# A change to a kernel

A Trainium2 kernel in raw Bass. Each change is traced through the code before it is run; then its result is given, and at the end why.

## The inputs

From the reference program:

~~~python
kernel_name = 'mk_lm_tower_d1_tok_ids1024_r4_bf1a18'
~~~

The reference program's inputs, by name, type and shape:

~~~text
x: int32 [4, 1024]
L0_tok_emb_table: float32 [50257, 256]
L0_attn_norm1_w: float32 [256]
L0_attn_norm1_b: float32 [256]
L0_attn_wq: float32 [256, 256]
L0_attn_bq: float32 [256]
L0_attn_wk: float32 [256, 256]
L0_attn_bk: float32 [256]
L0_attn_wv: float32 [256, 256]
L0_attn_bv: float32 [256]
L0_attn_wg: float32 [256, 256]
L0_attn_bg: float32 [256]
L0_attn_wo: float32 [256, 256]
L0_attn_bo: float32 [256]
L0_attn_gn_w: float32 [256]
L0_attn_gn_b: float32 [256]
L0_attn_norm2_w: float32 [256]
L0_attn_norm2_b: float32 [256]
L0_attn_w_in: float32 [256, 1364]
L0_attn_b_in: float32 [1364]
L0_attn_w_out: float32 [682, 256]
L0_attn_b_out: float32 [256]
L0_ffn_gate_w: float32 [256, 32]
L0_ffn_gate_b: float32 [32]
L0_ffn_w1: float32 [32, 256, 1024]
L0_ffn_b1: float32 [32, 1024]
L0_ffn_w2: float32 [32, 1024, 256]
L0_ffn_b2: float32 [32, 256]
~~~

## The kernel

This version passes the check below. Parts that the changes do not touch are left out, as marked.

~~~python
import concourse.bass as bass
from concourse import mybir
from contextlib import ExitStack
import numpy as np
f32 = mybir.dt.float32
f32r = mybir.dt.float32r
bf16 = mybir.dt.bfloat16
i32 = mybir.dt.int32
u32 = mybir.dt.uint32
ALU = mybir.AluOpType
ACT = mybir.ActivationFunctionType
AX = mybir.AxisListType
P = 128
B, S, D = 4, 1024, 256
T = B * S
KD = D // P
H, HD = 16, 16
J = 4
GT = J * P
G = T // GT
HID = 682
NH = -(-HID // P)
HW = [min(P, HID - n * P) for n in range(NH)]
E, F, C = 32, 1024, 308
MF = F // P
SP_ = 104
SJ = 3
CP = SP_ * SJ
ROW = D + 2
EPS = 1e-5
DUMP = CP
V_N1W, V_N1B, V_BQ, V_BK, V_BG, V_GNW, V_GNB, V_N2W, V_N2B = range(0, 18, 2)
V_BU = 18
V_BGL = V_BU + NH
V_ALL = V_BGL + NH
K_PE = 0
K_Q = K_PE + 8 * D
K_K = K_Q + KD * P
K_BD = K_K + KD * P
K_CAUSAL = K_BD + KD * P
K_ID = K_CAUSAL + P
K_STRICT = K_ID + P
K_IOTA = K_STRICT + P
K_TOK = K_IOTA + E
K_PAR = K_TOK + 8
K_ALL = K_PAR + 4
# ... lines 47 to 70 left out
def build(nc, idx, emb, consts, empty, vecs, rows, wq, wk, wv, wg, wo, w_in, w_out, gate_w, gate_b, w1, b1, w2, b2,
          out, xe):
    ctx = ExitStack()
    with ctx:
        place = [ctx]
        def sb(name, shape, dt=f32):
            return place[-1].enter_context(nc.sbuf_tensor(name, shape, dt))
        def sem(name):
            return ctx.enter_context(nc.semaphore(name))
# ... lines 80 to 83 left out
        B1 = sb("B1", [P, E, MF])
        B2 = sb("B2", [P, E, KD])
        W1 = sb("W1", [P, KD, F])
        W2 = sb("W2", [P, MF, D])
# ... lines 88 to 93 left out
        ones = sb("ones", [P, P], bf16)
        half = sb("half", [P, 64])
        euler = sb("euler", [P, J])
# ... lines 97 to 104 left out
        idxg = sb("idxg", [P, J], i32)
# ... lines 106 to 114 left out
        vz = sb("vz", [P, J, H * 4 * HD])
# ... lines 116 to 135 left out
        oacc = sb("oacc", [P, E], bf16)
# ... lines 137 to 163 left out
        bank = [ctx.enter_context(nc.psum_tensor(f"bank{n}", [P, 512], f32)) for n in range(8)]
        in_small, in_w, in_ffn, in_moe, in_empty = (sem(n) for n in ("in_small", "in_w", "in_ffn", "in_moe", "in_empty"))
        consts_set = sem("consts_set")
        strict_set = sem("strict_set")
        passed = sem("passed")
        slots_empty = sem("slots_empty")
        idx_in, emb_landed = sem("idx_in"), sem("emb_landed")
        h_set, stats_h, ve_h_set, va_h_set, r1_set, r2_set, a_set, an_set, abo_set = (
            sem(n) for n in ("h_set", "stats_h", "ve_h_set", "va_h_set", "r1_set", "r2_set", "a_set", "an_set", "abo_set"))
        xT_full, xT_taken = sem("xT_full"), sem("xT_taken")
        qk_full, qk_taken = sem("qk_full"), sem("qk_taken")
        gate_full, gate_taken = sem("gate_full"), sem("gate_taken")
        v_full, v_taken = sem("v_full"), sem("v_taken")
# ... lines 177 to 180 left out
        ret_full, ret_taken = sem("ret_full"), sem("ret_taken")
# ... lines 182 to 187 left out
        u_full, u_taken, g_full, prod_set = sem("u_full"), sem("u_taken"), sem("g_full"), sem("prod_set")
# ... lines 189 to 199 left out
        w1_in, w2_in = sem("w1_in"), sem("w2_in")
        w1h_set, w1l_set = sem("w1h_set"), sem("w1l_set")
        w2h_set, w2l_set = sem("w2h_set"), sem("w2l_set")
        meta_set = sem("meta_set")
        heh_set, hel_set = sem("heh_set"), sem("hel_set")
# ... lines 205 to 207 left out
        y_full, y_taken = sem("y_full"), sem("y_taken")
        yt_full, yt_taken = sem("yt_full"), sem("yt_taken")
        added = sem("added")
        block = ctx.enter_context(nc.Block())
        def wait(eng, s, n):
            if isinstance(n, int) and n <= 0:
                return
            eng.wait_ge(s, n)
        def wait_apart(eng, s, n):
            wait(eng, s, n)
            if not isinstance(n, int):
                eng.sem_inc(passed, 1)
        def own_columns(j, g, n):
            whole = vz[:, j, g * 256:g * 256 + 16]
            return bass.AP(whole.tensor, whole.offset, [list(whole.ap[0]), [256, n], [4 * HD + HD, 4], [1, HD]])
        def steps(eng, step):
            step(0, 0, True, False, True, 0)
            with eng.Fori(0, (G - 2) // 2) as i:
                for r in range(2):
                    step(i * 2 + (1 + r), (1 + r) % 2, True, True, True, i + r)
            step(G - 1, 1, True, True, False, G // 2 - 1)
            step(G, 0, False, True, False, G // 2)
        def experts(eng, part):
            part(0, 0, True, False, 1)
            part(1, 1, False, False, 1)
            with eng.Fori(0, (E - 4) // 2) as i:
                for r in range(2):
                    part(i * 2 + (2 + r), r, False, False, i + 2)
            part(E - 2, 0, False, False, E // 2)
            part(E - 1, 1, False, True, E // 2)
        @block.sync
        def _(sp):
            sp.dma_start(const[:, :], consts).then_inc(in_small, 16)
            sp.dma_start(vec[:, :], vecs).then_inc(in_small, 16)
            sp.dma_start(row[:, :, :], rows.partition_broadcast(P)).then_inc(in_small, 16)
            sp.dma_start(gb[:, :], gate_b.partition_broadcast(P)).then_inc(in_small, 16)
            sp.dma_start(Gw[:, :, :], gate_w.rearrange("(k p) n -> p k n", p=P)).then_inc(in_small, 16)
            for dst, src in ((Wq, wq), (Wk, wk), (Wg, wg), (Wv, wv), (Wo, wo)):
                sp.dma_start(dst[:, :, :], src.rearrange("(k p) n -> p k n", p=P)).then_inc(in_w, 16)
            sp.dma_start(Win[:, :, :], w_in.rearrange("(k p) n -> p k n", p=P)).then_inc(in_ffn, 16)
            full = HID // P
            sp.dma_start(Wout[:, 0:full, :], w_out[0:full * P, :].rearrange("(k p) n -> p k n", p=P)).then_inc(in_ffn, 16)
            sp.dma_start(Wout[0:HID - full * P, full, :], w_out[full * P:HID, :]).then_inc(in_ffn, 16)
            sp.dma_start(emptyrow, empty.rearrange("p j n -> p (j n)")).then_inc(in_empty, 16)
            sp.wait_ge(in_empty, 16)
            sp.dma_start(xe.rearrange("(e p j) n -> p e (j n)", e=E, p=SP_),
                         emptyrow.unsqueeze(1).to_broadcast([SP_, E, SJ * ROW])).then_inc(slots_empty, 16)
            sp.dma_start(out[T:T + DUMP, :].rearrange("(p j) d -> p (j d)", p=SP_), emptyrow[:, 0:SJ * D]).then_inc(slots_empty, 16)
            sp.dma_start(B1[:, :, :], b1).then_inc(in_moe, 16)
            sp.dma_start(B2[:, :, :], b2).then_inc(in_moe, 16)
            sp.dma_start(W1[:, :, :], w1[0]).then_inc(w1_in, 16)
            sp.dma_start(W2[:, :, :], w2[0]).then_inc(w2_in, 16)
            out_g = out[0:T, :].rearrange("(g j p) d -> g p j d", j=J, p=P)
            def step(s, par, first, second, ahead, seq):
                if second:
                    wait(sp, hf_set, 2 * s)
                    sp.dma_start(out_g[s - 1], hf[:, :, :]).then_inc(out_done, 16)
            steps(sp, step)
            sp.wait_ge(scattered, 16 * 2 * J * G)
            xe_e = xe.rearrange("(e p j) n -> e p j n", e=E, p=SP_)
            def part(e, b, first, last, n):
                if first:
                    sp.dma_start(xr[0][:, :, :], xe_e[0]).then_inc(xr_in[0], 16)
                if last:
                    return
                if not first:
                    wait(sp, xeT_full, KD * e)
                    wait(sp, meta_set, e)
                sp.dma_start(xr[1 - b][:, :, :], xe_e[e + 1]).then_inc(xr_in[1 - b], 16)
                wait(sp, w1l_set, KD * (e + 1))
                sp.dma_start(W1[:, :, :], w1[e + 1]).then_inc(w1_in, 16)
                wait(sp, w2l_set, KD * (e + 1))
                sp.dma_start(W2[:, :, :], w2[e + 1]).then_inc(w2_in, 16)
            experts(sp, part)
            sp.wait_ge(out_done, 16 * G)
        @block.gpsimd
        def _(pool):
            pool.memset(half[:, :], -0.5).then_inc(consts_set, 1)
            pool.memset(euler[:, :], float(np.e)).then_inc(consts_set, 1)
            pool.memset(ones[:, :], 1.0).then_inc(consts_set, 1)
            pool.memset(oacc[:, :], 0.0).then_inc(consts_set, 1)
            pool.memset(vz[:, :, :], 0.0).then_inc(consts_set, 1)
            pool.wait_ge(consts_set, 5)
            pool.wait_ge(in_small, 16 * 5)
            def gather(g):
                wait_apart(pool, h_set, g)
                pool.dma_start(idxg[:, :], idx[g]).then_inc(idx_in, 16)
                wait_apart(pool, idx_in, 16 * (g + 1))
                for j in range(J):
                    pool.indirect_dma_start(emb_in[:, j, :], None, emb,
                                            bass.IndirectOffsetOnAxis(ap=idxg[:, j:j + 1], axis=0)).then_inc(emb_landed, 16)
            def head(g, par):
                wait_apart(pool, emb_landed, 16 * J * (g + 1))
                pool.tensor_tensor(hres[par][:, :, :], emb_in[:, :, :], pe_tab[:, J * par:J * par + J, :],
                                   ALU.add).then_inc(h_set, 1)
            def head_roots(g, par):
                wait_apart(pool, stats_h, g + 1)
                pool.tensor_scalar(ve_h, mv_h[:, :, 1], EPS, None, ALU.add).then_inc(ve_h_set, 1)
                wait_apart(pool, ve_h_set, g + 1)
                pool.tensor_tensor(r1, ve_h, half[:, 0:J], ALU.pow).then_inc(r1_set, 1)
                wait_apart(pool, r1_set, g + 1)
                pool.tensor_tensor(va_h, r1, r1, ALU.mult).then_inc(va_h_set, 1)
                wait_apart(pool, va_h_set, 3 * g + 1)
                pool.tensor_tensor(va_h, va_h, mv_h[:, :, 1], ALU.mult).then_inc(va_h_set, 1)
                wait_apart(pool, va_h_set, 3 * g + 2)
                pool.tensor_scalar(va_h, va_h, EPS, None, ALU.add).then_inc(va_h_set, 1)
                wait_apart(pool, va_h_set, 3 * g + 3)
                pool.tensor_tensor(r2, va_h, half[:, 0:J], ALU.pow).then_inc(r2_set, 1)
            def a_plus_bo(g, par):
                wait_apart(pool, an_set, g + 1)
                pool.tensor_tensor(a[par][:, :, :], a[par][:, :, :],
                                   row[:, 1, :].unsqueeze(1).to_broadcast([P, J, D]), ALU.add).then_inc(abo_set, 1)
            gather(0)
            head(0, 0)
            head_roots(0, 0)
            a_plus_bo(0, 0)
            def step(s, par, first, second, ahead, seq):
                p = s - 1
                if ahead:
                    gather(s + 1)
                if second:
                    wait_apart(pool, wo_taken, 2 * s)
                    wait_apart(pool, out_done, 16 * p)
                    wait_apart(pool, xt_set, p)
                    pool.tensor_tensor(hf[:, :, :], hres[1 - par][:, :, :], a[1 - par][:, :, :], ALU.add).then_inc(hx_add, 1)
                    wait_apart(pool, hx_add, s)
                    pool.tensor_tensor(hf[:, :, :], hf[:, :, :], row[:, 2, :].unsqueeze(1).to_broadcast([P, J, D]),
                                       ALU.add).then_inc(hx_set, 1)
                if ahead:
                    head(s + 1, 1 - par)
                    head_roots(s + 1, 1 - par)
                if first:
                    for n in range(2):
                        if n == 1 and ahead:
                            a_plus_bo(s + 1, 1 - par)
                        wait_apart(pool, gvar_set, 2 * s + n + 1)
                        gv = gvar[:, 32 * n:32 * n + 32]
                        pool.tensor_scalar(gv, gv, 1.0 / HD, EPS, ALU.mult, ALU.add).then_inc(gve_set, 1)
                        wait_apart(pool, gve_set, 2 * s + n + 1)
                        pool.tensor_tensor(grst[:, 32 * n:32 * n + 32], gv, half[:, 0:32], ALU.pow).then_inc(grst_set, 1)
                if second:
                    wait_apart(pool, stats_3, s)
                    pool.tensor_scalar(ve_3, mv_3[:, :, 1], EPS, None, ALU.add).then_inc(ve_3_set, 1)
                    wait_apart(pool, ve_3_set, s)
                    pool.tensor_tensor(r_3, ve_3, half[:, 0:J], ALU.pow).then_inc(r_3_set, 1)
                    wait_apart(pool, dl_set, s)
                    pool.tensor_tensor(ed, euler[:, :], dl, ALU.pow).then_inc(ed_set, 1)
                if first:
                    wait_apart(pool, stats_2, s + 1)
                    pool.tensor_scalar(ve_2, mv_2[:, :, 1], EPS, None, ALU.add).then_inc(ve_2_set, 1)
                    wait_apart(pool, ve_2_set, s + 1)
                    pool.tensor_tensor(r_2, ve_2, half[:, 0:J], ALU.pow).then_inc(r_2_set, 1)
                if second:
                    pool.wait_ge(slots_empty, 32)
                    wait_apart(pool, slot_set, s)
                    wait_apart(pool, wt_set, s)
                    for j in range(J):
                        for k in range(2):
                            pool.indirect_dma_start(
                                xe, bass.IndirectOffsetOnAxis(ap=slot[:, 2 * j + k:2 * j + k + 1], axis=0),
                                pl[:, j, k, :], None, bounds_check=E * CP - 1, oob_is_err=False).then_inc(scattered, 16)
            steps(pool, step)
            def part(e, b, first, last, n):
                if first:
                    pool.wait_ge(out_done, 16 * G)
                wait_apart(pool, xr_in[b], 16 * n)
                wait_apart(pool, added, 16 * SJ * e)
                pool.tensor_copy(meta[b][:, :, :], xr[b][:, :, D:ROW]).then_inc(meta_set, 1)
                wait_apart(pool, meta_set, e + 1)
                wait_apart(pool, yt_taken, SJ * (e + 1))
                for j in range(SJ):
                    pool.indirect_dma_start(
                        out, bass.IndirectOffsetOnAxis(ap=meta[b][:, j, 0:1].bitcast(i32), axis=0),
                        yw[:, j, :], None, compute_op=ALU.add).then_inc(added, 16)
            experts(pool, part)
            pool.wait_ge(added, 16 * SJ * E)
        @block.scalar
        def _(act):
            act.wait_ge(in_small, 16 * 5)
            def vcol(n):
                return vec[:, n:n + 1]
            def normed(g, par):
                wait(act, a_set, g + 1)
                wait(act, r2_set, g + 1)
                for j in range(J):
                    last = act.activation(an[:, j, :], a[par][:, j, :], ACT.Copy, scale=r2[:, j:j + 1])
                last.then_inc(an_set, 1)
            def xT(g):
                for k in range(KD):
                    wait(act, xT_full, KD * g + k + 1)
                    act.activation(xnT[:, k, :], bank[6 + k][:, :], ACT.Identity,
                                   scale=vcol(V_N1W + k), bias=vcol(V_N1B + k)).then_inc(xT_taken, 1)
            normed(0, 0)
            xT(0)
            def step(s, par, first, second, ahead, seq):
                p = s - 1
                def u(j):
                    if not second:
                        return
                    wait(act, u_full, NH * p + j + 1)
                    wait(act, prod_set, NH * p + max(j - 1, 0))
                    w = HW[j]
                    act.activation(su[0:w, j % 2, :], bank[4][0:w, :], ACT.Silu,
                                   bias=vec[0:w, V_BU + j:V_BU + j + 1]).then_inc(u_taken, 1)
                def take_ret(c):
                    if not first:
                        return
                    wait(act, ret_full, J * s + c + 1)
                    if c == 0:
                        wait(act, gn_set, 2 * s)
                    act.activation(ret[:, c, :], bank[6][:, 0:D], ACT.Copy).then_inc(ret_taken, 1)
                def squares(n):
                    if not first:
                        return
                    wait(act, xc_set, 2 * s + n + 1)
                    wait(act, gvar_set, 2 * s + n)
                    act.activation(sq[:, :, :], ret[:, 2 * n:2 * n + 2, :], ACT.Square).then_inc(sq_set, 1)
# ... lines 425 to 444 left out
                take_ret(0)
                u(2)
                take_ret(1)
                u(3)
                squares(0)
                take_ret(2)
                u(4)
                take_ret(3)
                if ahead:
                    normed(s + 1, 1 - par)
                u(5)
                squares(1)
                if first:
                    for m in range(KD):
                        wait(act, gnT_full, KD * s + m + 1)
                        act.activation(gnT[:, m, :], bank[m][:, :], ACT.Identity,
                                       scale=vcol(V_GNW + m), bias=vcol(V_GNB + m)).then_inc(gnT_taken, 1)
                if second:
# ... lines 463 to 467 left out
            steps(act, step)
            act.wait_ge(in_moe, 32)
            def part(e, b, first, last, n):
                def xe_high(e):
                    for k in range(KD):
                        wait(act, xeT_full, KD * e + k + 1)
                        act.activation(xeh[:, k, :], bank[4 + k][:, 0:CP], ACT.Copy).then_inc(xeh_set, 1)
                def w1_high(e):
                    wait(act, w1_in, 16 * (e + 1))
                    wait(act, h1_full, MF * e)
                    for k in range(KD):
                        act.activation(W1h[:, k, :], W1[:, k, :], ACT.Copy).then_inc(w1h_set, 1)
                def w2_high(e, k):
                    if k == 0:
                        wait(act, w2_in, 16 * (e + 1))
                        wait(act, y_full, KD * e)
                    act.activation(W2h[:, 4 * k:4 * k + 4, :], W2[:, 4 * k:4 * k + 4, :], ACT.Copy).then_inc(w2h_set, 1)
                def weighted(e, b):
                    wait(act, added, 16 * SJ * e)
                    wait(act, meta_set, e + 1)
                    for j in range(SJ):
                        wait(act, yt_full, SJ * e + max(j + 1, 2))
                        act.activation(yw[:, j, :], bank[4 + j // 2][0:SP_, (j % 2) * D:(j % 2 + 1) * D], ACT.Copy,
                                       scale=meta[b][:, j, 1:2]).then_inc(yt_taken, 1)
                if first:
                    xe_high(0)
                    w1_high(0)
                for m in range(MF):
                    wait(act, h1_full, MF * e + m + 1)
                    wait(act, hel_set, MF * e + m - 1 if m > 1 or not first else 0)
                    act.activation(he[:, m % 2, :], bank[m % 4][:, 0:CP], ACT.Gelu,
                                   bias=B1_col(e, m)).then_inc(h1_taken, 1)
                    if m == 1 or m == 3:
                        w2_high(e, m // 2)
                    if m == 5 and not first:
                        weighted(e - 1, 1 - b)
                if not last:
                    xe_high(e + 1)
                    w1_high(e + 1)
                else:
                    weighted(e, b)
            def B1_col(e, m):
                return B1[:, :, :].rearrange("p e m -> p (e m)")[:, bass.ds(e * MF + m, 1)]
            experts(act, part)
        @block.vector
        def _(dve):
            dve.wait_ge(in_small, 16 * 5)
            dve.tensor_copy(strict[:, :], const[:, K_STRICT:K_IOTA]).then_inc(strict_set, 1)
            dve.tensor_copy(tokf[:, :], tok0).then_inc(strict_set, 1)
            dve.wait_ge(consts_set, 5)
            def stats(x, st, mv, done, n_bn):
                for j in range(J):
                    last = dve.bn_stats(st[:, j, :], x[:, j, :])
                last.then_inc(bn, 1)
                wait_apart(dve, bn, n_bn)
                for j in range(J):
                    last = dve.bn_aggr(mv[:, j, :], st[:, j, :])
                last.then_inc(done, 1)
            def bn_count(s, first, second, ahead, which):
                n = 1 + (3 * s - 1 if not (isinstance(s, int) and s == 0) else 0)
                if isinstance(s, int) and s == G:
                    n = 1 + 3 * s - 2
                order = [ahead, second, first]
                return n + sum(order[:which + 1])
            def head_stats(g, par, n_bn):
                wait(dve, h_set, g + 1)
                stats(hres[par], st_h, mv_h, stats_h, n_bn)
            def head_norm(g, par):
                wait(dve, r1_set, g + 1)
                wait(dve, hx_add, g - 1)
# ... lines 538 to 543 left out
            def step(s, par, first, second, ahead, seq):
                p = s - 1
                def glu(j):
                    if not second:
                        return
                    w = HW[j]
                    wait(dve, g_full, NH * p + j + 1)
                    wait(dve, u_taken, NH * p + j + 1)
                    dve.scalar_tensor_tensor(prodT[0:w, j, :], bank[5][0:w, :], vec[0:w, V_BGL + j:V_BGL + j + 1],
                                             su[0:w, j % 2, :], ALU.add, ALU.mult).then_inc(prod_set, 1)
# ... lines 554 to 560 left out
                def next_state(c):
                    if not first:
                        return
                    wait(dve, kv_full, J * s + c + 1)
                    if par == 0 and c == 0:
                        dve.tensor_tensor(state[:, :], bank[7][:, 0:D], bd_tab, ALU.mult).then_inc(state_set, 1)
                        return
                    dve.tensor_tensor(stmp[:, :], bank[7][:, 0:D], state[:, :], ALU.add).then_inc(kv_added, 1)
                    dve.wait_ge(kv_added, seq * 7 + (4 * par + c))
                    dve.tensor_tensor(state[:, :], stmp[:, :], bd_tab, ALU.mult).then_inc(state_set, 1)
                def gn_mean(n):
                    if not first:
                        return
                    r4 = ret[:, 2 * n:2 * n + 2, :].rearrange("p j (h d) -> p (j h) d", h=H)
                    gs = gsum[:, 32 * n:32 * n + 32]
                    wait(dve, ret_taken, J * s + 2 * n + 2)
                    dve.tensor_reduce(gs, r4, AX.X, ALU.add).then_inc(gsum_set, 1)
                    wait(dve, gsum_set, 2 * s + n + 1)
                    dve.scalar_tensor_tensor(r4, gs.unsqueeze(2).to_broadcast([P, 32, HD]), -1.0 / HD, r4,
                                             ALU.mult, ALU.add).then_inc(xc_set, 1)
                def gn_var(n):
                    if not first:
                        return
                    wait(dve, sq_set, 2 * s + n + 1)
                    if n == 0:
                        wait(dve, grst_set, 2 * s)
                    dve.tensor_reduce(gvar[:, 32 * n:32 * n + 32],
                                      sq[:, :, :].rearrange("p j (h d) -> p (j h) d", h=H), AX.X, ALU.add).then_inc(gvar_set, 1)
# ... lines 589 to 613 left out
                next_state(1)
                mask(2)
                glu(3)
                gn_mean(0)
                next_state(2)
                mask(3)
                glu(4)
                gn_var(0)
                next_state(3)
                if ahead:
                    head_norm(s + 1, 1 - par)
                glu(5)
                gn_mean(1)
                gn_var(1)
                if second:
                    wait(dve, hx_set, s)
                    for i in range(2):
                        wait(dve, o_full, 2 * p + i + 1)
                        dve.tensor_tensor(hf[:, 2 * i:2 * i + 2, :], bank[4 + i][:, :].rearrange("p (j d) -> p j d", j=2),
                                          hf[:, 2 * i:2 * i + 2, :], ALU.add).then_inc(hf_set, 1)
# ... lines 634 to 650 left out
                if first:
                    for m in range(KD):
                        wait(dve, gnT_taken, KD * s + m + 1)
                        dve.tensor_tensor(gnT[:, m, :], gnT[:, m, :], gateT[:, m, :], ALU.mult).then_inc(gg_set, 1)
                def residual(i):
                    if not first:
                        return
                    wait(dve, abo_set, s + 1)
                    wait(dve, wo_full, 2 * s + i + 1)
                    dve.tensor_tensor(a[par][:, 2 * i:2 * i + 2, :], bank[2 + i][:, :].rearrange("p (j d) -> p j d", j=2),
                                      a[par][:, 2 * i:2 * i + 2, :], ALU.add).then_inc(wo_taken, 1)
                residual(0)
                if second:
                    wait(dve, lg_full, s)
                    dve.tensor_tensor(lgs[:, :, :], bank[4][:, 0:J * E].rearrange("p (j e) -> p j e", j=J),
                                      gb[:, :].unsqueeze(1).to_broadcast([P, J, E]), ALU.add).then_inc(lg_taken, 1)
                    wait_apart(dve, lg_taken, s)
                    for j in range(J):
# ... lines 669 to 678 left out
                    dve.tensor_tensor(oh[:, :, :], iota.unsqueeze(1).to_broadcast([P, J * 2, E]),
                                      idf[:, :, :].rearrange("p j k -> p (j k)").unsqueeze(2).to_broadcast([P, J * 2, E]),
                                      ALU.is_equal).then_inc(oh_set, 1)
                    wait(dve, oh_set, s)
                    o4 = oh[:, :, :].rearrange("p (j k) e -> p j k e", k=2)
                    dve.tensor_tensor(osum[:, :, :], o4[:, :, 0, :], o4[:, :, 1, :], ALU.add).then_inc(osum_set, 1)
                residual(1)
                if first:
                    wait(dve, wo_taken, 2 * s + 2)
                    stats(a[par], st_2, mv_2, stats_2, bn_count(s, first, second, ahead, 2))
                if second:
                    wait(dve, ed_set, s)
                    dve.tensor_scalar(den, ed, 1.0, None, ALU.add).then_inc(route, 1)
                    dve.wait_ge(route, 7 * p + 2)
                    dve.reciprocal(wt1, den).then_inc(route, 1)
# ... lines 694 to 706 left out
                    dve.wait_ge(route, 7 * p + 5)
                    dve.tensor_tensor(oacc[:, :], oacc[:, :], osg[:, :], ALU.add).then_inc(oacc_set, 1)
                    dve.scalar_tensor_tensor(slf, idf[:, :, :].rearrange("p j k -> p (j k)"), float(CP), pos,
                                             ALU.mult, ALU.add).then_inc(route, 1)
                    dve.tensor_scalar(over, pos, float(C), 1e6, ALU.is_ge, ALU.mult).then_inc(route, 1)
                    dve.wait_ge(route, 7 * p + 7)
                    dve.tensor_tensor(slot[:, :], slf, over, ALU.add).then_inc(slot_set, 1)
# ... lines 714 to 720 left out
            def part(e, b, first, last, n):
                def xe_low(e):
                    for k in range(KD):
                        wait(dve, xeh_set, KD * e + k + 1)
                        dve.tensor_tensor(xel[:, k, :], bank[4 + k][:, 0:CP], xeh[:, k, :].bitcast(f32),
                                          ALU.subtract).then_inc(xel_set, 1)
                def w1_low(e):
                    for k in range(KD):
                        wait(dve, w1h_set, KD * e + k + 1)
                        dve.tensor_tensor(W1l[:, k, :], W1[:, k, :], W1h[:, k, :].bitcast(f32),
                                          ALU.subtract).then_inc(w1l_set, 1)
                def w2_low(e, k):
                    wait(dve, w2h_set, KD * e + k + 1)
                    t = slice(4 * k, 4 * k + 4)
                    dve.tensor_tensor(W2l[:, t, :], W2[:, t, :], W2h[:, t, :].bitcast(f32), ALU.subtract).then_inc(w2l_set, 1)
                if first:
                    xe_low(0)
                    w1_low(0)
                for m in range(MF):
                    wait(dve, h1_taken, MF * e + m + 1)
                    dve.tensor_copy(heh[:, m, :], he[:, m % 2, :]).then_inc(heh_set, 1)
                    wait(dve, heh_set, MF * e + m + 1)
                    dve.tensor_tensor(hel[:, m, :], he[:, m % 2, :], heh[:, m, :].bitcast(f32), ALU.subtract).then_inc(hel_set, 1)
                    if m == 2 or m == 4:
                        w2_low(e, m // 2 - 1)
                if not last:
                    xe_low(e + 1)
                    w1_low(e + 1)
                for k in range(KD):
                    wait(dve, y_full, KD * e + k + 1)
                    if k == 0:
                        wait(dve, yt_full, SJ * e)
                    dve.tensor_scalar(yT[:, k, :], bank[6 + k][:, 0:CP],
                                      B2[:, :, :].rearrange("p e k -> p (e k)")[:, bass.ds(e * KD + k, 1)], None,
                                      ALU.add).then_inc(y_taken, 1)
            dve.wait_ge(in_moe, 32)
            experts(dve, part)
        @block.tensor
        def _(pe):
            pe.wait_ge(in_small, 16 * 5)
            pe.wait_ge(strict_set, 2)
            pe.wait_ge(consts_set, 5)
            def mm(o, l, r, start, stop, loose=False):
                return pe.matmul(o, l, r, start=start, stop=stop, skip_group_check=loose)
            def xT(g):
                wait(pe, an_set, g + 1)
                wait(pe, ret_taken, J * g)
                wait(pe, state_set, J * g)
# ... lines 769 to 774 left out
            def step(s, par, first, second, ahead, seq):
                p = s - 1
                def glu(j):
                    if not second:
                        return
                    w = HW[j]
                    if j == 0:
                        wait(pe, x2T_taken, KD * s)
                        if first:
                            wait(pe, gate_taken, KD * (s + 1))
                        else:
                            wait(pe, lg_taken, p)
                            wait(pe, cnt_taken, p)
                    wait(pe, u_taken, NH * p + j)
                    for k in range(KD):
                        last = mm(bank[4][0:w, :], Win[:, k, j * P:j * P + w], x2T[:, k, :], k == 0, k == KD - 1)
                    last.then_inc(u_full, 1)
                    wait(pe, prod_set, NH * p + j)
                    for k in range(KD):
                        last = mm(bank[5][0:w, :], Win[:, k, HID + j * P:HID + j * P + w], x2T[:, k, :], k == 0, k == KD - 1)
                    last.then_inc(g_full, 1)
# ... lines 796 to 808 left out
                def chunk(c):
                    t = slice(c * P, (c + 1) * P)
                    empty_state = par == 0 and c == 0
                    if c > 0:
                        wait(pe, ret_taken, J * s + c)
                    if not empty_state:
                        wait(pe, state_set, J * s + c)
                        for m in range(KD):
                            mm(bank[6][:, m * P:(m + 1) * P], qT[:, m, t], state[:, m * P:(m + 1) * P], m == 0, False, True)
                    for m in range(KD):
                        last = mm(bank[7][:, m * P:(m + 1) * P], ktok[:, c, m * P:(m + 1) * P], own_columns(c, 2 * m, 2),
                                  True, True)
                    last.then_inc(kv_full, 1)
                    for q in range(4):
                        wait(pe, sc_masked, 16 * s + 4 * c + q + 1)
                        for n in range(4):
                            h = 4 * q + n
                            last = mm(bank[6][:, h // 4 * 64:h // 4 * 64 + 64], sm[:, q, n, :], vz[:, c, h * 64:h * 64 + 64],
                                      empty_state and q == 0 and n == 0, q == 3 and n == 3, True)
                        if q == 3:
                            last.then_inc(ret_full, 1)
                        if c < J - 1:
                            score(c + 1, q)
# ... lines 832 to 877 left out
                        score(0, q)
                    if second:
                        wait(pe, x2T_taken, KD * s)
                    wait(pe, kt_taken, 2 * (s + 1))
                    wait(pe, v_taken, 2 * (s + 1))
                for c in range(J):
                    glu(c + 1)
                    if first:
                        chunk(c)
                glu(NH - 1)
                if second:
                    wait(pe, prod_set, NH * s)
                    for i in range(2):
                        for jj in range(2):
                            j = 2 * i + jj
                            for n in range(NH):
                                w = HW[n]
                                last = mm(bank[4 + i][:, jj * D:(jj + 1) * D], prodT[0:w, n, j * P:(j + 1) * P],
                                          Wout[0:w, n, :], n == 0, n == NH - 1)
                        last.then_inc(o_full, 1)
                if first:
                    wait(pe, gn_set, 2 * (s + 1))
                    wait(pe, sc_masked, 16 * (s + 1))
                    for m in range(KD):
# ... lines 902 to 911 left out
                if ahead:
                    xT(s + 1)
                def out_proj(i):
                    if not first:
                        return
                    wait(pe, gg_set, KD * (s + 1))
                    for jj in range(2):
                        j = 2 * i + jj
                        for m in range(KD):
                            last = mm(bank[2 + i][:, jj * D:(jj + 1) * D], gnT[:, m, j * P:(j + 1) * P], Wo[:, m, :],
                                      m == 0, m == KD - 1)
                    last.then_inc(wo_full, 1)
                out_proj(0)
                if second:
                    wait(pe, xtT_taken, KD * s)
                    for j in range(J):
                        for k in range(KD):
                            last = mm(bank[4][:, j * E:(j + 1) * E], xtT[:, k, j * P:(j + 1) * P], Gw[:, k, :], k == 0, k == KD - 1)
                    last.then_inc(lg_full, 1)
                out_proj(1)
                if second:
                    wait(pe, osum_set, s)
                    wait(pe, oacc_set, p)
                    for j in range(J):
                        o = bank[5][:, j * E:(j + 1) * E]
                        mm(o, strict[:, :], osum[:, j, :], True, False)
                        for i in range(j):
                            mm(o, ones[:, :], osum[:, i, :], False, False)
                        last = mm(o, ones[:, :], oacc[:, :], False, True)
                    last.then_inc(cnt_full, 1)
            def chunk(c):
                chunk(c).then_inc(ret_full, 1)
            steps(pe, step)
            def part(e, b, first, last, n):
                def to_features(e, b, n):
                    wait(pe, xr_in[b], 16 * n)
                    wait(pe, yt_taken, SJ * (e - 1) if not first or e else 0)
                    for k in range(KD):
                        for j in range(SJ):
                            ins = pe.transpose(bank[4 + k][:, j * SP_:(j + 1) * SP_], xr[b][:, j, k * P:(k + 1) * P],
                                               const[0:SP_, K_ID:K_ID + SP_])
                        ins.then_inc(xeT_full, 1)
                def to_tokens(e):
                    wait(pe, y_taken, KD * (e + 1))
                    wait(pe, xel_set, KD * (e + 2) if not last or not same(e) else KD * E)
                    for j in range(SJ):
                        for k in range(KD):
                            ins = pe.transpose(bank[4 + j // 2][0:SP_, (j % 2) * D + k * P:(j % 2) * D + (k + 1) * P],
                                               yT[:, k, j * SP_:(j + 1) * SP_], ident)
                        ins.then_inc(yt_full, 1)
                def same(x):
                    return isinstance(x, int) and x == E - 1
                def product(o, high, low, n, steps):
                    for k in range(steps):
                        n(k)
                        (ah, bh), (al, bl) = high(k), low(k)
                        for t, (x, y) in enumerate(((ah, bh), (ah, bl), (al, bh))):
                            ins = mm(o, x, y, k == 0 and t == 0, k == steps - 1 and t == 2)
                    return ins
                if first:
                    to_features(0, 0, 1)
                wait(pe, w1l_set, KD * (e + 1))
                wait(pe, xel_set, KD * (e + 1))
                for m in range(MF):
                    wait(pe, h1_taken, MF * e + m - 3 if m > 3 or not first else 0)
                    t = slice(m * P, (m + 1) * P)
                    product(bank[m % 4][:, 0:CP], lambda k: (W1h[:, k, t], xeh[:, k, :]),
                            lambda k: (W1l[:, k, t], xel[:, k, :]), lambda k: None, KD).then_inc(h1_full, 1)
                    if m == 3 and not first:
                        to_tokens(e - 1)
                if not last:
                    to_features(e + 1, 1 - b, n if b == 0 else n + 1)
                wait(pe, w2l_set, KD * (e + 1))
                for k in range(KD):
                    t = slice(k * P, (k + 1) * P)
                    wait(pe, y_taken, KD * e)
                    product(bank[6 + k][:, 0:CP], lambda m: (W2h[:, m, t], heh[:, m, :]),
                            lambda m: (W2l[:, m, t], hel[:, m, :]),
                            lambda m: wait(pe, hel_set, MF * e + m + 1) if k == 0 else None, MF).then_inc(y_full, 1)
                if last:
                    to_tokens(e)
            experts(pe, part)
def kernel(**x):
    import concourse.bacc as _bacc
    from concourse.bass_utils import run_bass_kernel_spmd as _run
    def get(name):
        return np.asarray(x[name])
# ... lines 999 to 1001 left out
    A, M = "L0_attn_", "L0_ffn_"
# ... lines 1003 to 1021 left out
    args = [nc.dram_tensor(n, v.shape, mybir.dt.from_np(v.dtype), kind="ExternalInput").ap() for n, v in arrays.items()]
    out = nc.dram_tensor("out", [T + DUMP, D], f32, kind="ExternalOutput").ap()
    xe = nc.dram_tensor("xe", [E * CP, ROW], f32, kind="Internal").ap()
# ... lines 1025 to 1028 left out
~~~

## The check

Each version is built for the chip and then run in the instruction-level simulator with its race detector on. The run must end, and the outputs must be finite and agree with the reference within bounds. A version can fail by a data race, a semaphore race, a deadlock, NaN or inf, wrong values, a read of memory that it has not written, or a refusal by the build. The simulator fills memory that was never written with NaN and refuses most reads of bytes that still belong to an earlier tile. The race detector takes semaphore waits and drains, with what follows from them, as order. Queue order serves between TensorE's matmuls and transposes, except in the row-tile case below; on another engine it does not order a compute instruction's write after an earlier compute instruction's read, whatever the distance. It also counts as data races, when nothing orders them, two engines on one PSUM bank and 32-partition quadrant, reads included; two matmuls from different row tiles of one tiling mode into one bank and quadrant; and two Pool instructions in which different Q7 cores both read or both write the same 16 partitions, the cores being counted from each operand's start partition. A wait on an engine's compute instruction covers its earlier compute instructions. Most reads of SBUF or PSUM bytes last written under another tensor's name are refused, padding included.

## Change 1, to the kernel above

~~~diff
--- before.py
+++ after.py
@@ -167,7 +167,7 @@
         strict_set = sem("strict_set")
         passed = sem("passed")
         slots_empty = sem("slots_empty")
-        idx_in, emb_landed = sem("idx_in"), sem("emb_landed")
+        first_idx_in, idx_in, emb_landed = sem("first_idx_in"), sem("idx_in"), sem("emb_landed")
         h_set, stats_h, ve_h_set, va_h_set, r1_set, r2_set, a_set, an_set, abo_set = (
             sem(n) for n in ("h_set", "stats_h", "ve_h_set", "va_h_set", "r1_set", "r2_set", "a_set", "an_set", "abo_set"))
         xT_full, xT_taken = sem("xT_full"), sem("xT_taken")
@@ -222,9 +222,11 @@
             return bass.AP(whole.tensor, whole.offset, [list(whole.ap[0]), [256, n], [4 * HD + HD, 4], [1, HD]])
         def steps(eng, step):
             step(0, 0, True, False, True, 0)
-            with eng.Fori(0, (G - 2) // 2) as i:
+            step(1, 1, True, True, True, 0)
+            with eng.Fori(0, (G - 4) // 2) as i:
                 for r in range(2):
-                    step(i * 2 + (1 + r), (1 + r) % 2, True, True, True, i + r)
+                    step(i * 2 + (2 + r), r, True, True, True, i + 1)
+            step(G - 2, 0, True, True, True, G // 2 - 1)
             step(G - 1, 1, True, True, False, G // 2 - 1)
             step(G, 0, False, True, False, G // 2)
         def experts(eng, part):
@@ -237,6 +239,7 @@
             part(E - 1, 1, False, True, E // 2)
         @block.sync
         def _(sp):
+            sp.dma_start(idxg[:, :], idx[0]).then_inc(first_idx_in, 16)
             sp.dma_start(const[:, :], consts).then_inc(in_small, 16)
             sp.dma_start(vec[:, :], vecs).then_inc(in_small, 16)
             sp.dma_start(row[:, :, :], rows.partition_broadcast(P)).then_inc(in_small, 16)
@@ -249,14 +252,15 @@
             sp.dma_start(Wout[:, 0:full, :], w_out[0:full * P, :].rearrange("(k p) n -> p k n", p=P)).then_inc(in_ffn, 16)
             sp.dma_start(Wout[0:HID - full * P, full, :], w_out[full * P:HID, :]).then_inc(in_ffn, 16)
             sp.dma_start(emptyrow, empty.rearrange("p j n -> p (j n)")).then_inc(in_empty, 16)
+            sp.dma_start(B1[:, :, :], b1).then_inc(in_moe, 16)
+            sp.dma_start(B2[:, :, :], b2).then_inc(in_moe, 16)
+            sp.dma_start(W1[:, :, :], w1[0]).then_inc(w1_in, 16)
+            sp.dma_start(W2[:, :, :], w2[0]).then_inc(w2_in, 16)
+            sp.wait_ge(emb_landed, 16 * J)
             sp.wait_ge(in_empty, 16)
             sp.dma_start(xe.rearrange("(e p j) n -> p e (j n)", e=E, p=SP_),
                          emptyrow.unsqueeze(1).to_broadcast([SP_, E, SJ * ROW])).then_inc(slots_empty, 16)
             sp.dma_start(out[T:T + DUMP, :].rearrange("(p j) d -> p (j d)", p=SP_), emptyrow[:, 0:SJ * D]).then_inc(slots_empty, 16)
-            sp.dma_start(B1[:, :, :], b1).then_inc(in_moe, 16)
-            sp.dma_start(B2[:, :, :], b2).then_inc(in_moe, 16)
-            sp.dma_start(W1[:, :, :], w1[0]).then_inc(w1_in, 16)
-            sp.dma_start(W2[:, :, :], w2[0]).then_inc(w2_in, 16)
             out_g = out[0:T, :].rearrange("(g j p) d -> g p j d", j=J, p=P)
             def step(s, par, first, second, ahead, seq):
                 if second:
@@ -282,17 +286,13 @@
             sp.wait_ge(out_done, 16 * G)
         @block.gpsimd
         def _(pool):
-            pool.memset(half[:, :], -0.5).then_inc(consts_set, 1)
-            pool.memset(euler[:, :], float(np.e)).then_inc(consts_set, 1)
-            pool.memset(ones[:, :], 1.0).then_inc(consts_set, 1)
-            pool.memset(oacc[:, :], 0.0).then_inc(consts_set, 1)
-            pool.memset(vz[:, :, :], 0.0).then_inc(consts_set, 1)
-            pool.wait_ge(consts_set, 5)
-            pool.wait_ge(in_small, 16 * 5)
             def gather(g):
                 wait_apart(pool, h_set, g)
-                pool.dma_start(idxg[:, :], idx[g]).then_inc(idx_in, 16)
-                wait_apart(pool, idx_in, 16 * (g + 1))
+                if not (isinstance(g, int) and g == 0):
+                    pool.dma_start(idxg[:, :], idx[g]).then_inc(idx_in, 16)
+                    wait_apart(pool, idx_in, 16 * g)
+                else:
+                    pool.wait_ge(first_idx_in, 16)
                 for j in range(J):
                     pool.indirect_dma_start(emb_in[:, j, :], None, emb,
                                             bass.IndirectOffsetOnAxis(ap=idxg[:, j:j + 1], axis=0)).then_inc(emb_landed, 16)
@@ -318,6 +318,12 @@
                 pool.tensor_tensor(a[par][:, :, :], a[par][:, :, :],
                                    row[:, 1, :].unsqueeze(1).to_broadcast([P, J, D]), ALU.add).then_inc(abo_set, 1)
             gather(0)
+            pool.memset(half[:, :], -0.5).then_inc(consts_set, 1)
+            pool.memset(euler[:, :], float(np.e)).then_inc(consts_set, 1)
+            pool.memset(ones[:, :], 1.0).then_inc(consts_set, 1)
+            pool.memset(oacc[:, :], 0.0).then_inc(consts_set, 1)
+            pool.wait_ge(consts_set, 4)
+            pool.wait_ge(in_small, 16 * 5)
             head(0, 0)
             head_roots(0, 0)
             a_plus_bo(0, 0)
@@ -338,13 +344,13 @@
                     head_roots(s + 1, 1 - par)
                 if first:
                     for n in range(2):
-                        if n == 1 and ahead:
-                            a_plus_bo(s + 1, 1 - par)
                         wait_apart(pool, gvar_set, 2 * s + n + 1)
                         gv = gvar[:, 32 * n:32 * n + 32]
                         pool.tensor_scalar(gv, gv, 1.0 / HD, EPS, ALU.mult, ALU.add).then_inc(gve_set, 1)
                         wait_apart(pool, gve_set, 2 * s + n + 1)
                         pool.tensor_tensor(grst[:, 32 * n:32 * n + 32], gv, half[:, 0:32], ALU.pow).then_inc(grst_set, 1)
+                if ahead:
+                    a_plus_bo(s + 1, 1 - par)
                 if second:
                     wait_apart(pool, stats_3, s)
                     pool.tensor_scalar(ve_3, mv_3[:, :, 1], EPS, None, ALU.add).then_inc(ve_3_set, 1)
@@ -448,12 +454,12 @@
                 u(3)
                 squares(0)
                 take_ret(2)
+                take_ret(3)
+                squares(1)
                 u(4)
-                take_ret(3)
+                u(5)
                 if ahead:
                     normed(s + 1, 1 - par)
-                u(5)
-                squares(1)
                 if first:
                     for m in range(KD):
                         wait(act, gnT_full, KD * s + m + 1)
@@ -490,20 +496,20 @@
                         act.activation(yw[:, j, :], bank[4 + j // 2][0:SP_, (j % 2) * D:(j % 2 + 1) * D], ACT.Copy,
                                        scale=meta[b][:, j, 1:2]).then_inc(yt_taken, 1)
                 if first:
+                    w1_high(0)
                     xe_high(0)
-                    w1_high(0)
                 for m in range(MF):
                     wait(act, h1_full, MF * e + m + 1)
                     wait(act, hel_set, MF * e + m - 1 if m > 1 or not first else 0)
                     act.activation(he[:, m % 2, :], bank[m % 4][:, 0:CP], ACT.Gelu,
                                    bias=B1_col(e, m)).then_inc(h1_taken, 1)
-                    if m == 1 or m == 3:
+                    if m == 0 or m == 2:
                         w2_high(e, m // 2)
-                    if m == 5 and not first:
+                    if m == 4 and not first:
                         weighted(e - 1, 1 - b)
                 if not last:
+                    w1_high(e + 1)
                     xe_high(e + 1)
-                    w1_high(e + 1)
                 else:
                     weighted(e, b)
             def B1_col(e, m):
@@ -511,10 +517,11 @@
             experts(act, part)
         @block.vector
         def _(dve):
+            dve.memset(vz[:, :, :], 0.0).then_inc(strict_set, 1)
             dve.wait_ge(in_small, 16 * 5)
             dve.tensor_copy(strict[:, :], const[:, K_STRICT:K_IOTA]).then_inc(strict_set, 1)
             dve.tensor_copy(tokf[:, :], tok0).then_inc(strict_set, 1)
-            dve.wait_ge(consts_set, 5)
+            dve.wait_ge(consts_set, 4)
             def stats(x, st, mv, done, n_bn):
                 for j in range(J):
                     last = dve.bn_stats(st[:, j, :], x[:, j, :])
@@ -617,14 +624,14 @@
                 gn_mean(0)
                 next_state(2)
                 mask(3)
-                glu(4)
                 gn_var(0)
                 next_state(3)
+                gn_mean(1)
+                gn_var(1)
+                glu(4)
                 if ahead:
                     head_norm(s + 1, 1 - par)
                 glu(5)
-                gn_mean(1)
-                gn_var(1)
                 if second:
                     wait(dve, hx_set, s)
                     for i in range(2):
@@ -659,7 +666,6 @@
                     wait(dve, wo_full, 2 * s + i + 1)
                     dve.tensor_tensor(a[par][:, 2 * i:2 * i + 2, :], bank[2 + i][:, :].rearrange("p (j d) -> p j d", j=2),
                                       a[par][:, 2 * i:2 * i + 2, :], ALU.add).then_inc(wo_taken, 1)
-                residual(0)
                 if second:
                     wait(dve, lg_full, s)
                     dve.tensor_tensor(lgs[:, :, :], bank[4][:, 0:J * E].rearrange("p (j e) -> p j e", j=J),
@@ -682,6 +688,7 @@
                     wait(dve, oh_set, s)
                     o4 = oh[:, :, :].rearrange("p (j k) e -> p j k e", k=2)
                     dve.tensor_tensor(osum[:, :, :], o4[:, :, 0, :], o4[:, :, 1, :], ALU.add).then_inc(osum_set, 1)
+                residual(0)
                 residual(1)
                 if first:
                     wait(dve, wo_taken, 2 * s + 2)
@@ -734,19 +741,20 @@
                     t = slice(4 * k, 4 * k + 4)
                     dve.tensor_tensor(W2l[:, t, :], W2[:, t, :], W2h[:, t, :].bitcast(f32), ALU.subtract).then_inc(w2l_set, 1)
                 if first:
+                    w1_low(0)
                     xe_low(0)
-                    w1_low(0)
                 for m in range(MF):
                     wait(dve, h1_taken, MF * e + m + 1)
                     dve.tensor_copy(heh[:, m, :], he[:, m % 2, :]).then_inc(heh_set, 1)
                     wait(dve, heh_set, MF * e + m + 1)
                     dve.tensor_tensor(hel[:, m, :], he[:, m % 2, :], heh[:, m, :].bitcast(f32), ALU.subtract).then_inc(hel_set, 1)
-                    if m == 2 or m == 4:
-                        w2_low(e, m // 2 - 1)
+                    if m == 1 or m == 3:
+                        w2_low(e, m // 2)
                 if not last:
-                    xe_low(e + 1)
                     w1_low(e + 1)
                 for k in range(KD):
+                    if k == 1 and not last:
+                        xe_low(e + 1)
                     wait(dve, y_full, KD * e + k + 1)
                     if k == 0:
                         wait(dve, yt_full, SJ * e)
@@ -758,8 +766,8 @@
         @block.tensor
         def _(pe):
             pe.wait_ge(in_small, 16 * 5)
-            pe.wait_ge(strict_set, 2)
-            pe.wait_ge(consts_set, 5)
+            pe.wait_ge(strict_set, 3)
+            pe.wait_ge(consts_set, 4)
             def mm(o, l, r, start, stop, loose=False):
                 return pe.matmul(o, l, r, start=start, stop=stop, skip_group_check=loose)
             def xT(g):
@@ -881,17 +889,20 @@
                     wait(pe, kt_taken, 2 * (s + 1))
                     wait(pe, v_taken, 2 * (s + 1))
                 for c in range(J):
-                    glu(c + 1)
+                    if c < J - 1:
+                        glu(c + 1)
                     if first:
                         chunk(c)
+                glu(NH - 2)
                 glu(NH - 1)
                 if second:
-                    wait(pe, prod_set, NH * s)
                     for i in range(2):
                         for jj in range(2):
                             j = 2 * i + jj
                             for n in range(NH):
                                 w = HW[n]
+                                if j == 0:
+                                    wait(pe, prod_set, NH * p + max(n + 1, NH - 1))
                                 last = mm(bank[4 + i][:, jj * D:(jj + 1) * D], prodT[0:w, n, j * P:(j + 1) * P],
                                           Wout[0:w, n, :], n == 0, n == NH - 1)
                         last.then_inc(o_full, 1)
@@ -921,13 +932,13 @@
                             last = mm(bank[2 + i][:, jj * D:(jj + 1) * D], gnT[:, m, j * P:(j + 1) * P], Wo[:, m, :],
                                       m == 0, m == KD - 1)
                     last.then_inc(wo_full, 1)
-                out_proj(0)
                 if second:
                     wait(pe, xtT_taken, KD * s)
                     for j in range(J):
                         for k in range(KD):
                             last = mm(bank[4][:, j * E:(j + 1) * E], xtT[:, k, j * P:(j + 1) * P], Gw[:, k, :], k == 0, k == KD - 1)
                     last.then_inc(lg_full, 1)
+                out_proj(0)
                 out_proj(1)
                 if second:
                     wait(pe, osum_set, s)
@@ -939,8 +950,6 @@
                             mm(o, ones[:, :], osum[:, i, :], False, False)
                         last = mm(o, ones[:, :], oacc[:, :], False, True)
                     last.then_inc(cnt_full, 1)
-            def chunk(c):
-                chunk(c).then_inc(ret_full, 1)
             steps(pe, step)
             def part(e, b, first, last, n):
                 def to_features(e, b, n):
@@ -979,15 +988,17 @@
                             lambda k: (W1l[:, k, t], xel[:, k, :]), lambda k: None, KD).then_inc(h1_full, 1)
                     if m == 3 and not first:
                         to_tokens(e - 1)
-                if not last:
-                    to_features(e + 1, 1 - b, n if b == 0 else n + 1)
-                wait(pe, w2l_set, KD * (e + 1))
+                def second_operands(m):
+                    wait(pe, w2l_set, KD * e + m // 4 + 1)
+                    wait(pe, hel_set, MF * e + m + 1)
                 for k in range(KD):
+                    if k == 1 and not last:
+                        to_features(e + 1, 1 - b, n if b == 0 else n + 1)
                     t = slice(k * P, (k + 1) * P)
                     wait(pe, y_taken, KD * e)
                     product(bank[6 + k][:, 0:CP], lambda m: (W2h[:, m, t], heh[:, m, :]),
                             lambda m: (W2l[:, m, t], hel[:, m, :]),
-                            lambda m: wait(pe, hel_set, MF * e + m + 1) if k == 0 else None, MF).then_inc(y_full, 1)
+                            second_operands if k == 0 else lambda m: None, MF).then_inc(y_full, 1)
                 if last:
                     to_tokens(e)
             experts(pe, part)
~~~

### Trace

1. Hunks in order.
- New semaphore `first_idx_in`.
- `steps`: step 1 and step G-2 are peeled.
- SP: loads `idxg` first; B1/B2/W1/W2 loads move up; the `xe` fill waits on `emb_landed`.
- Pool: `gather(0)` precedes four memsets; `idx_in` counts drop by one group; `a_plus_bo` moves after both gv pairs.
- ACT: `take_ret(3)`, `squares(1)`, `u(4)`, `u(5)`, `normed`; in experts, `w1_high` precedes `xe_high`, with `w2_high` at m 0/2 and `weighted` at 4.
- DVE: memsets `vz` on `strict_set`; `gn_mean(1)`/`gn_var(1)` precede `glu(4)`; `residual(0)` is later; `w2_low` is at m 1/3; `xe_low(e+1)` comes between the two yT writes.
- PE: waits 3 and 4; `glu(4)` follows chunk 3; the output product into banks 4/5 waits on `prod_set` per n; logits precede `out_proj(0)`; a dead `chunk` goes; `to_features` is at k==1; W2 waits are per half.

2. Loop split. G = 4096/512 = 8. Printed steps are 0, 1, then i=0: 2,3, i=1: 4,5, then 6, 7, 8. Parities are 0,1,0,1,0,1,0,1,0. seq should be s//2: s=2,3 give 1, s=4,5 give 2, s=6 gives 3. `bn_count` base for s=1 is 1+2=3 and for s=6 is 18, both 3s: one head count, two in step 0, three per later step. `kv_added` at s=3, c=0 waits 7+4=11: 3+4+3+1=11. Counts agree.

3. Index path. `gather(0)` waits `first_idx_in` 16, raised by SP's first DMA. `gather(1)` waits `h_set` 1, loads, and waits `idx_in` 16*1. The rewrite of `idxg` follows `h_set`, which follows `emb_landed` 64, so the gathers reading it have ended. SP's `emb_landed` 64 can be met only by the first four gathers, because gather 1 starts after Pool has seen 64. None of those needs a later SP instruction, so no cycle forms.

4. Constants. Pool waits `consts_set` 4 before `half` is read. `vz` is now zeroed by DVE under the first of three `strict_set` increments, and PE waits for 3. Any consumer of `v_full` inherits that order. The hidden writer of `vz` is in left-out lines, but a V product comes from PE after that wait. No printed waiter keeps 5.

5. Could the reordered `gn` path deadlock? For s=1: ACT `take_ret(3)` needs chunk 3, which PE issues before `glu(4)`. DVE `gn_mean(1)` needs `ret_taken` 8; `squares(1)` needs `xc_set` 4 and `gvar_set` 3, both earlier on DVE. `gn_var(1)` then frees DVE for `glu(4)`. PE `glu(4)` needs `u_taken` 4 and `prod_set` 4, from `u(3)` and `glu(3)`, both earlier. Pool's second gv pair needs `gvar_set` 4, before `head_norm`; `a_plus_bo(2)` then needs `normed(2)`, which needs `head_norm(2)` and Pool's earlier roots. No cycle.

6. Activation buffer `su`. `u(4)` writes slot 0 after `prod_set` NH*p+3, so `glu(2)` has read it. `u(5)` waits for +4, so `glu(3)` has read slot 1. This holds.

7. The output product. At s=1, p=0, NH=6. Before, `wait(pe, prod_set, NH * s)` waited for 6 before any write of bank 4. Now for j=0, n=0 the wait is `NH * p + max(n + 1, NH - 1)` = 5, and only n=5 waits for 6. Who still reads banks 4 and 5?
Bank 5: `glu(5)` on DVE reads `bank[5][0:w]`. Bank 5 is written under i=1, after j=0, n=5 has waited for 6. Closed.
Bank 4: ACT's `u(5)` executes `act.activation(su[0:w, j % 2, :], bank[4][0:w, :], ACT.Silu, ...)` with w = 682-640 = 42, then raises `u_taken` to 6.

8. Does any wait put that read before PE's next write? PE in `glu(5)` waits `u_taken` NH*p+5 = 5 (the read of `u(4)`), writes bank 4, raises `u_full` to 6, waits `prod_set` 5, and writes bank 5. It then enters the output loop: `prod_set` 5 is already met, and `mm(bank[4][:, 0:256], prodT[0:128, 0, 0:128], Wout..., True, False)` issues.
`prod_set` 5 comes from DVE `glu(4)`, which waited `u_taken` 5, not 6. Only `glu(5)` waits `u_taken` 6, and its increment makes `prod_set` 6. Thus n=0 to n=4 write bank 4 with nothing ordering them after `u(5)`.
The write covers 128 partitions and columns 0..255; the read covers partitions 0..41 and columns 0..511, so bytes overlap in quadrants 0 and 1. The Trainium skill's PSUM page says the hardware does not arbitrate or stall here and that a TensorE write with a ScalarE read in one bank and quadrant at once is a collision. PE queue order says nothing about ACT's read.

9. Might an omitted line close it? The printed code runs from `glu(NH - 1)` straight to the output loop, and the whole `glu` body is printed. No gap lies there. The same shape recurs at each step with `second`.

10. Tail reorders. Logits write bank 4 after `xtT_taken` KD*s; `out_proj(0)` writes bank 2 afterwards, and DVE takes the logits before `residual(0)`. The orders match. The dead `chunk` sat outside `step`, whose own `chunk` is local, so its removal changes nothing.

11. Experts. `w2_high` k=0 waits `y_full` KD*e, so the previous W2h readers are done; PE waits `w2l_set` KD*e+1 for m<4 and +2 for m≥4. At e=0 these are 1 and 2. `to_features(e+1)` waits `yt_taken` SJ*e, raised by `weighted(e-1)` at m=4. DVE `xe_low(e+1)` sits after the k=0 yT, which needs PE's k=0 product and `yt_full` SJ*e, both from PE instructions issued before `to_features`. ACT's `xe_high(e+1)` waits on that same transpose. `to_tokens(e)` in the next part waits `xel_set` KD*(e+2), before which bank 4/5 reads have ended. No fault appears.

12. Weighing. The shapes build, the counts meet and no cycle was found. The missing `u_taken` 6 before bank 4 is overwritten is a conflict without order at step 1, independent of timing for a detector that follows waits. Wrong values could follow on some schedules, but the race is met first. The forecast is a data race between PE and ACT on bank 4.

Verdict before the run: it fails with a data race (chance of passing: 4 in 100).

### Result

The version failed with a data race.

~~~text
PsumBankConflict: PSUM bank conflict (core 0): Activation READ(bank4) and the earlier PE WRITE(bank4) both use PSUM bank 4, partitions 0-31, and nothing orders them: the earlier instruction is PE instruction #411 and engine Activation is only synchronized with PE instructions through #404.
Prior Instruction I-4184 :  PE Matmult wait:S[prod_set]>=5 out=[dt.float32@bank4_set:[[512, 128], [1, 256]]] in=[dt.float32@Wout_set+1024:[[1536, 128], [1, 256]], dt.float32@prodT_set+2048:[[3072, 128], [1, 128]]] start_tensor_calc=False stop_tensor_calc=False tile_size=(128, 128) tile_position=(0, 0) 
Current Instruction I-1021 : ACT Activation wait:S[prod_set]>=4 out=[dt.float32@su_set+512:[[1024, 42], [1, 512]]] in=[dt.float32@bank4_set:[[512, 42], [1, 512]], dt.float32@vec_set+23:[[30, 42], [1, 1]], 1, 0] func=ActivationFunctionType.Silu  update:S[u_taken]++1
~~~

## Trying a fix

Step 8 found this: `vec_set+23` (18+5) and 42 partitions mark `u(5)`'s read; PE #411, with `Wout_set+1024` = 4*256, is the j=0, n=4 product behind `prod_set` 5. PE needs `u_taken` NH*s before the first product; the staggered `prod_set` waits can stay.

~~~diff
--- before.py
+++ after.py
@@ -897,4 +897,5 @@
                 glu(NH - 1)
                 if second:
+                    wait(pe, u_taken, NH * s)
                     for i in range(2):
                         for jj in range(2):
~~~

NH*s equals NH*p + 6, which `u(5)` raises after reading bank 4, so every product write there follows. `u(5)` needs `u_full` 6 and `prod_set` 4, both supplied before this wait, so no cycle forms. Bank 5 is first written after `prod_set` 6. Counts and buffers are unchanged. The remaining risk is a fault in the change's later reorders, hidden so far by this early one; the printed expert waits recount cleanly. Chance of passing: 88 in 100.

The patched version passed the check.

The run confirms the forecast: with `u_taken` at NH*s the race is gone and no fault hidden behind it appeared; the patched version was not run on a chip. The patch cures the fault. It gives up only the overlap of `u(5)`'s read with the first products, which shared bank 4; the products of n = 0 to 4 may still overlap DVE's `glu(5)`. The printed code shows no second place to mend.

## Why change 1 failed

The deciding rule is that two engines on one PSUM bank and quadrant need an order. It stands in the check and in the Trainium skill's PSUM page. Before the change, `wait(pe, prod_set, NH * s)` supplied that order through DVE's `glu(5)`, which waits for `u(5)`. A chip (not run) could be harmed: the Silu could read product values, or the overlap could raise `PSUM_COLLISION` with wrong reads.

The trace in hindsight. The forecast before the first run was right, and steps 7 and 8 decided it. Step 4 rested on left-out lines for the writer of `vz`, and step 10 partly for `xtT_taken`. The result settles the doubt of step 9: no unseen wait orders the pair. The patched version keeps the change's reorders, so the closings of steps 3, 5 and 11 held in the check.

To carry over. When one wait for a final count is split into smaller counts, list every buffer and PSUM bank that the final count also protected through another engine's waits, and check each against the count that is waited for before its own first reuse: here bank 4 is rewritten after 5, bank 5 only after 6.
